# A change to a kernel

A Trainium2 kernel in raw Bass. Each change is traced through the code before it is run; then its result is given, and at the end why.

## The inputs

From the reference program:

~~~python
kernel_name = 'mk_adaln_ffn_d1_seqx_r2_033c92'
~~~

The reference program's inputs, by name, type and shape:

~~~text
x: float32 [32, 128, 2048]
condB_codebook: float32 [32]
L0_cond_weight: float32 [2048, 2048]
L0_cond_scale_log: float32 [2048, 16, 1]
L0_cond_lora_A: float32 [64, 2048]
L0_cond_lora_B: float32 [2048, 64]
L0_ffn_W_base: float32 [2048, 2048]
L0_ffn_b_base: float32 [2048]
L0_ffn_A_w: float32 [16, 2048]
L0_ffn_B_w: float32 [2048, 16]
L0_ffn_router_w: float32 [8, 2048]
L0_ffn_cores: float32 [8, 16, 16]
~~~

## The kernel

This version passes the check below.

~~~python
import numpy as np
from contextlib import ExitStack
import concourse.bass as bass
import concourse.mybir as mybir
F32 = mybir.dt.float32
F32R = mybir.dt.float32r
I32 = mybir.dt.int32
U8 = mybir.dt.uint8
ALU = mybir.AluOpType
ACT = mybir.ActivationFunctionType
AXX = mybir.AxisListType.X
D = 2048
H = D // 2
NB = 16
NQ = 2 * NB
NT = 32
NE = 8
NR = 16
XW = NE + NR
DX = D + XW
NC = 32
NJ = NC - 1
NP = 6
NV = NJ - NP
SPARE_AT = (0, 3, 9, 13, 17, 21)
CUT = (0, 384, 768, 1152, 1664, DX)
NCH = 5
GROW = float(2.0 ** 100)
FULL = 255.0
GROUP = (2, 3, 4, 4, 3)
NG = len(GROUP)
FIRST = tuple(sum(GROUP[:g]) for g in range(NG + 1))
GC_BEFORE = tuple(NCH * sum(n - 1 for n in GROUP[1:max(g, 1)]) for g in range(NG))
LAST = NG - 1
N0 = GROUP[0]
NMAX = max(GROUP)
LOOK0, LOOK = 1, 2
RAW = 2 * NMAX + 3
HIGH = 2 * NMAX
NM = 3
NS = NB * NCH
RING = 6
AHEAD = 3
ACT_CHUNKS, DVE_CHUNKS = (0, 2), (1, 3, 4)
PER_SLOT = tuple(len(range(p, NT, 3)) for p in range(3))
PER_RING = tuple(len(range(r, NS, RING)) for r in range(RING))
HOME = (2, 2, 0, 0, 1, 1)
RELEASED = (NS - 4, NS - 2, NS)
DIRECT = 4
QUAD = ((1, 4), (5, 4), (9, 4), (13, 3))
NDELTA = 16 * len(QUAD)
COMPUTE = (
    "es", "bk", "pd", "dl", "wg", "n", "neg", "mk", "mp", "ac", "tm", "pp", "cl", "ws", "we", "wh", "wl",
    "row", "g0", "hi", "lo", "used", "gc", "gh", "gl", "xh", "xl", "mc", "ea", "ed",
    "bw0", "bshi", "bs", "cr0", "s1", "s0", "m4", "mf", "m5", "e4", "ef", "e5",
    "mx", "nm", "ex", "sm", "rc", "pr", "z", "pz", "zt", "pm", "mh", "ml",
)
LOADS = (
    "sl", "lb", "cb", "id", "lf", "la0", "la1", "ds0", "ds1", "dq0", "dq1", *(f"w{r}" for r in range(RAW)), "r0", "r1", "r2",
    *(f"k{r}" for r in range(RING)), "x0", "x1", "x2", "pi0", "pi1", "pi2", "po0", "po1", "po2", "os0", "os1", "os2",
    "bw", "bb", "cr",
)
def group_of(b):
    return next(g for g in range(NG) if FIRST[g] <= b < FIRST[g + 1])
def units(q):
    for j in range(NV):
        yield ("unit", q, j)
        if j == 8 and q not in (2 * b for b in FIRST):
            yield ("split", q - 1)
    yield ("effect", q)
def startup():
    for q in range(2 * N0 + LOOK0):
        for j in range(NV):
            yield ("unit", q, j)
            if j == 7 and 0 < q <= 2 * N0:
                yield ("rows", q - 1)
            if j == 4 and 3 <= q <= 2 * N0 and q % 2:
                yield ("rows_out", (q - 3) // 2)
            if j == 12 and q == 2 * N0:
                yield ("x_first", 0)
        yield ("effect", q)
    yield ("rows_out", N0 - 1)
def weights_of(g, ahead):
    late = [ev for ev in ahead if ev[0] == "split"]
    ahead = [ev for ev in ahead if ev[0] != "split"]
    done = 0
    for s in range(NS):
        yield ("slot", g, s)
        if s % NB == NB - 1:
            yield ("chunk_out", g, s // NB)
        if s == NS - 10:
            yield ("x_first", g)
        goal = max(done, min(len(ahead), len(ahead) * (s + 1) // (NS - 6)))
        yield from ahead[done:goal]
        done = goal
    yield from late
def tokens_of(g, rest):
    done = 0
    for t in range(NT):
        for c in range(NCH):
            yield ("chunk", g, t, c)
            goal = max(done, min(len(rest), len(rest) * (NCH * t + c + 1) // (NT * NCH - 10)))
            yield from rest[done:goal]
            done = goal
    yield ("split", 2 * FIRST[g + 2] - 1)
    yield ("close", g)
def last_tokens():
    for t in range(-1, NT):
        yield ("step", t)
        if t + 1 < NT:
            yield ("route", t + 1)
        if t < 0:
            yield ("turn", 0)
            yield ("mix", 0)
            continue
        for c in range(NCH - 1):
            yield ("last", t, c)
            if c == 1 and t + 1 < NT:
                yield ("turn", t + 1)
            if c == 2 and t + 1 < NT:
                yield ("mix", t + 1)
        yield ("rest", t)
def walk():
    yield from startup()
    ready = 2 * N0 + LOOK0
    for g in range(NG):
        if g:
            ready = 2 * FIRST[g + 1] + (LOOK if g < LAST else 0)
            yield from weights_of(g, [ev for q in range(2 * FIRST[g + 1], ready) for ev in units(q)])
        if g < LAST:
            yield from tokens_of(g, [ev for q in range(ready, 2 * FIRST[g + 2]) for ev in units(q)])
    yield from last_tokens()
class Room:
    def __init__(self, nc, ctx):
        self.nc = nc
        self.top = -(-nc.sbuf_base // 32) * 32
        raw = [self.space(H * 4) for _ in range(RAW)]
        self.wr = [self.put(f"wr{r}", at, H) for r, at in enumerate(raw)]
        self.wl = [self.put(f"wl{r}", at, H, F32R) for r, at in enumerate(raw)]
        self.wh = [self.take(f"wh{r}", H, F32R) for r in range(HIGH)]
        self.gh = [self.take(f"gh{k}", DX, F32R) for k in range(NMAX)]
        at_gh, at_gl = self.top - DX * 4, self.top + (NMAX - 1) * DX * 4
        self.gl = [self.take(f"gl{k}", DX, F32R) for k in range(NMAX)]
        self.la = [self.put(f"la{k}", at_gh + 2048 * k, 512) for k in range(2)]
        self.lf = self.put("lf", at_gh + 4096, 128)
        self.ds = [self.put(f"ds{k}", at_gl + 4096 * k, H) for k in range(2)]
        at_x = [self.space(NMAX * 512) for _ in range(3)]
        self.xw = [self.put(f"xw{p}", at, NMAX * 128) for p, at in enumerate(at_x)]
        self.xl = [self.put(f"xl{p}", at, NMAX * 128, F32R) for p, at in enumerate(at_x)]
        self.xh = [self.take(f"xh{p}", NMAX * 128, F32R) for p in range(3)]
        at_p = [self.space(DX * 4) for _ in range(3)]
        self.part = [self.put(f"part{p}", at, DX) for p, at in enumerate(at_p)]
        self.rows = [self.put(f"rows{p}", at, DX) for p, at in enumerate(at_p)]
        at_k = [at_p[HOME[r]] + (r % 2) * 4096 for r in range(RING)]
        self.kw = [self.put(f"kw{r}", at, 512) for r, at in enumerate(at_k)]
        self.kl = [self.put(f"kl{r}", at, 512, F32R) for r, at in enumerate(at_k)]
        self.kh = [self.put(f"kh{r}", at + 2048, 512, F32R) for r, at in enumerate(at_k)]
        at_dl = self.top
        self.dl = [self.take(f"dl{k}", H) for k in range(2)]
        at_pp = self.top
        self.pp = self.take("pp", H)
        self.tm = self.take("tm", H)
        self.mk = [self.take(f"mk{k}", H, U8) for k in range(NM)]
        self.mp = [self.take(f"mp{k}", H, U8) for k in range(2)]
        at_lb = self.top
        self.lb = self.take("lb", H)
        self.sc = self.take("sc", NB * NB)
        self.rs = self.take("rs", NB * NB)
        self.idn = self.take("idn", 128)
        self.cb = self.take("cb", NC)
        self.cn = self.take("cn", NC)
        self.u = self.take("u", NC + 1)
        self.th = self.take("th", NJ)
        self.bj = self.take("bj", NJ)
        self.dj = self.take("dj", NJ)
        self.sm = self.take("sm", 2)
        assert self.top <= nc.sbuf_usable_end
        self.tmp = self.put("tmp", at_x[0], 1536)
        self.bw = self.put("bw", at_dl, D)
        self.bs = self.put("bs", at_pp, D, F32R, 96)
        self.sa = [self.put(f"sa{k}", at_lb + 512 * k, 128, F32R, 96) for k in range(3)]
        self.z = self.put("z", at_lb + 1536, 128)
        self.zt = self.put("zt", at_lb + 2048, 128)
        self.cr = self.put("cr", at_lb + 2560, 96)
        self.ex = self.put("ex", at_lb + 2944, NE)
        self.pe = self.put("pe", at_lb + 2976, NE)
        self.st = self.put("st", at_lb + 3008, 4)
        def bank(name, n=1):
            return ctx.enter_context(nc.psum_tensor(name, [128, n * 512], F32))[:]
        self.acc = bank("acc", 2)
        self.pd = bank("pd")
        self.m = [bank(f"m{c}") for c in range(NCH)]
        self.pz, self.pm, self.p5 = self.acc[:, 0:512], self.acc[:, 512:1024], self.pd
    def put(self, name, at, n, dtype=F32, rows=128):
        return self.nc.alloc_sbuf_tensor_at(name, [rows, n], dtype, offset=at)[:]
    def space(self, size):
        at = self.top
        self.top += -(-size // 32) * 32
        return at
    def take(self, name, n, dtype=F32):
        return self.put(name, self.space(n * (1 if dtype is U8 else 4)), n, dtype)
def grouped(t, a):
    return t.rearrange("p (a i) -> p a i", a=a)
def per_group(t, g0, n):
    return t[:, g0:g0 + n].unsqueeze(2).to_broadcast([128, n, 128])
def width(c):
    return CUT[c + 1] - CUT[c]
def cols(c):
    return slice(CUT[c], CUT[c + 1])
def k_landed(g, s):
    return 16 * ((g - 1) * PER_RING[s % RING] + s // RING + 1)
def slot_round(g, t):
    return 16 * (g * PER_SLOT[t % 3] + t // 3 + 1)
def wait_consumed(e, S, q):
    g = group_of(q // 2)
    if g == 0:
        e.wait_ge(S["row"], NB * (q // 2 + 1))
    else:
        e.wait_ge(S["used"], NS * g)
def wait_evacuated(e, S, g, t, c):
    if g == 0 and c in ACT_CHUNKS:
        e.wait_ge(S["ea"], len(ACT_CHUNKS) * t + ACT_CHUNKS.index(c) + 1)
    elif g == 0:
        e.wait_ge(S["ed"], len(DVE_CHUNKS) * t + DVE_CHUNKS.index(c) + 1)
    else:
        e.wait_ge(S["ed"], len(DVE_CHUNKS) * NT + NCH * NT * (g - 1) + NCH * t + c + 1)
def delta_places():
    places = {(0, 1): ("direct", 2), (0, 3): ("direct", 3)}
    places.update({(0, 5 + n): ("delta", n) for n in range(16)})
    late = [(q, j) for q in range(2 * N0 + 1, NQ) for j in (3, 9, 15, 21)]
    places.update({at: ("delta", 16 + n) for n, at in zip(range(NDELTA - 16), late)})
    return places
DELTA_AT = delta_places()
def raw_of(q):
    return q % RAW
def high_of(q):
    return q % HIGH
LOG2E, LN2H, LN2L = 1.4426950408889634, 0.693359375, -2.12194440054690581e-4
EXP = (1.0 / 40320, 1.0 / 5040, 1.0 / 720, 1.0 / 120, 1.0 / 24, 1.0 / 6, 0.5, 1.0, 1.0)
def scale_steps(e, R, S):
    s, kf, r, p2 = R.tmp[:, 0:256], R.tmp[:, 256:512], R.tmp[:, 512:768], R.tmp[:, 768:1024]
    k1, k2 = R.tmp[:, 1024:1280].bitcast(I32), R.tmp[:, 1280:1536].bitcast(I32)
    es = S["es"]
    e.wait_ge(S["sl"], 16)
    yield e.tensor_scalar(s, R.sc, 100.0, -110.0, ALU.min, ALU.max).then_inc(es, 1)
    e.wait_ge(es, 1)
    yield e.tensor_scalar(k2, s, LOG2E, None, ALU.mult).then_inc(es, 1)
    e.wait_ge(es, 2)
    yield e.tensor_copy(kf, k2).then_inc(es, 1)
    e.wait_ge(es, 3)
    yield e.scalar_tensor_tensor(r, kf, -LN2H, s, ALU.mult, ALU.add).then_inc(es, 1)
    e.wait_ge(es, 4)
    yield e.scalar_tensor_tensor(r, kf, -LN2L, r, ALU.mult, ALU.add).then_inc(es, 1)
    e.wait_ge(es, 5)
    yield e.tensor_scalar(p2, r, EXP[0], EXP[1], ALU.mult, ALU.add).then_inc(es, 1)
    e.wait_ge(es, 6)
    yield e.tensor_tensor(p2, p2, r, ALU.mult).then_inc(es, 1)
    for n, c in enumerate(EXP[2:-1]):
        e.wait_ge(es, 7 + n)
        yield e.scalar_tensor_tensor(p2, p2, c, r, ALU.add, ALU.mult).then_inc(es, 1)
    e.wait_ge(es, 13)
    yield e.tensor_scalar(p2, p2, EXP[-1], None, ALU.add).then_inc(es, 1)
    e.wait_ge(es, 14)
    yield e.tensor_scalar(k1, k2, 1, None, ALU.arith_shift_right).then_inc(es, 1)
    e.wait_ge(es, 15)
    yield e.tensor_tensor(k2, k2, k1, ALU.subtract).then_inc(es, 1)
    for n, k in enumerate((k1, k2)):
        e.wait_ge(es, 16 + 2 * n)
        yield e.tensor_scalar(k, k, 127.0, None, ALU.add).then_inc(es, 1)
        e.wait_ge(es, 17 + 2 * n)
        yield e.tensor_scalar(k, k, 23, None, ALU.logical_shift_left).then_inc(es, 1)
    e.wait_ge(es, 20)
    yield e.tensor_tensor(p2, p2, R.tmp[:, 1024:1280], ALU.mult).then_inc(es, 1)
    e.wait_ge(es, 21)
    yield e.tensor_tensor(R.sc, p2, R.tmp[:, 1280:1536], ALU.mult).then_inc(es, 1)
    e.wait_ge(es, 22)
    yield e.reciprocal(R.rs[:, 0:NB], R.sc[:, 0:NB]).then_inc(es, 1)
    yield e.reciprocal(R.rs[:, NB:], R.sc[:, NB:]).then_inc(es, 1)
SCALE_FIRST, SCALE_READY = 23, 24
def book_steps(e, R, S):
    cb, cn, th, dj, sm, u = R.cb, R.cn, R.th, R.dj, R.sm, R.u
    bk = S["bk"]
    e.wait_ge(S["cb"], 16)
    yield e.tensor_scalar(cn, cb, -1.0, None, ALU.mult).then_inc(bk, 1)
    e.wait_ge(bk, 1)
    yield e.tensor_tensor(cn, cn, cb, ALU.max).then_inc(bk, 1)
    e.wait_ge(bk, 2)
    yield e.tensor_reduce(sm[:, 0:1], cn, AXX, ALU.max).then_inc(bk, 1)
    e.wait_ge(bk, 3)
    yield e.tensor_scalar(sm[:, 0:1], sm[:, 0:1], 1e-8, None, ALU.max).then_inc(bk, 1)
    e.wait_ge(bk, 4)
    yield e.reciprocal(sm[:, 1:2], sm[:, 0:1]).then_inc(bk, 1)
    e.wait_ge(bk, 5)
    yield e.tensor_scalar(cn, cb, sm[:, 1:2], None, ALU.mult).then_inc(bk, 1)
    e.wait_ge(bk, 6)
    yield e.tensor_tensor(th, cn[:, 0:NJ], cn[:, 1:NC], ALU.add).then_inc(bk, 1)
    e.wait_ge(bk, 7)
    yield e.tensor_scalar(th, th, 0.5, None, ALU.mult).then_inc(bk, 1)
    yield e.tensor_tensor(dj, cn[:, 1:NC], cn[:, 0:NJ], ALU.subtract).then_inc(bk, 1)
    e.wait_ge(bk, 9)
    yield e.tensor_scalar(dj, dj, 1.0 / FULL, None, ALU.mult).then_inc(bk, 1)
    yield e.memset(u[:, 0:1], -3e38).then_inc(bk, 1)
    yield e.memset(u[:, NC:NC + 1], 3e38).then_inc(bk, 1)
    for n, g in enumerate((16, 8, 4, 2, 1)):
        m = NC // (2 * g)
        e0, e1 = g, g + 2 * g * (m - 1) + 1
        e.wait_ge(bk, 12 + 2 * n)
        yield e.tensor_tensor(u[:, e0:e1:2 * g], th[:, e0 - 1:e1 - 1:2 * g], u[:, e0 - g:e1 - g:2 * g],
                              ALU.max).then_inc(bk, 1)
        e.wait_ge(bk, 13 + 2 * n)
        yield e.tensor_tensor(u[:, e0:e1:2 * g], u[:, e0:e1:2 * g], u[:, e0 + g:e1 + g:2 * g],
                              ALU.min).then_inc(bk, 1)
    e.wait_ge(bk, 22)
    yield e.tensor_scalar(R.bj, u[:, 1:NC], -GROW, None, ALU.mult).then_inc(bk, 1)
BOOK_READY = 23
def sync_program(e, R, S, io, part, delta, out):
    def raw(q):
        b, h = q // 2, q % 2
        if q >= RAW:
            wait_consumed(e, S, q - RAW)
        e.dma_start(R.wr[raw_of(q)], io["w"][b][:, h * H:(h + 1) * H]).then_inc(S[f"w{raw_of(q)}"], 16)
    def lora(Q):
        first, n = QUAD[Q]
        if Q >= 2:
            e.wait_ge(S["pd"], DIRECT + 16 * (Q - 1))
        e.dma_start(R.la[Q % 2][:, 0:128 * n], io["la"][:, 128 * first:128 * (first + n)]).then_inc(S[f"la{Q % 2}"], 16)
    def delta_out(n):
        ot, p = n % 16, n // 2 % 2
        first, many = QUAD[n // 16]
        e.wait_ge(S["dl"], DIRECT + n + 1)
        e.dma_start(delta[first:first + many, :, (ot - 1) * 128:(ot + 1) * 128].rearrange("b p i -> p b i"),
                    R.ds[p][:, 0:256 * many].rearrange("p (b i) -> p b i", b=many)).then_inc(S[f"ds{p}"], 16)
    def delta_in(q):
        b, h = q // 2, q % 2
        pairs = 8 * ((b - 1) // 4) + 4 * h + 4
        for p in range(2):
            e.wait_ge(S[f"ds{p}"], 16 * (pairs // 2))
        e.wait_ge(S["we"], q - 1)
        e.dma_start(R.dl[q % 2], delta[b, :, h * H:(h + 1) * H]).then_inc(S[f"dq{q % 2}"], 16)
    def row(r):
        if r >= 3:
            e.wait_ge(S["row"], r - 2)
        e.dma_start(R.rows[r % 3], io["wb"][r % NB]).then_inc(S[f"r{r % 3}"], 16)
    def weight(g, s):
        r, c, t = s % RING, s // NB, s % NB
        if s >= RING:
            e.wait_ge(S["used"], NS * (g - 1) + s - RING + 1)
        else:
            p = HOME[r]
            e.wait_ge(S[f"po{p}"], 16 * g * PER_SLOT[p])
        e.dma_start(R.kw[r][:, 0:width(c)], io["wb"][t][:, cols(c)]).then_inc(S[f"k{r}"], 16)
    def load_x(g, t):
        if t >= 3 and g < LAST:
            e.wait_ge(S["mc"], NCH * (NT * g + t - 2))
        elif t >= 3:
            e.wait_ge(S["mf"], 4 * (t - 2))
        elif g:
            e.wait_ge(S["mc"], NCH * NT * g)
        a, n = FIRST[g] * 128, GROUP[g] * 128
        e.dma_start(R.xw[t % 3][:, 0:n], io["x"][t][:, a:a + n]).then_inc(S[f"x{t % 3}"], 16)
    def load_part(g, t):
        if t < 3:
            e.wait_ge(S["used"], NS * (g - 1) + RELEASED[t])
        elif g < LAST:
            e.wait_ge(S[f"po{t % 3}"], slot_round(g, t - 3))
        else:
            e.wait_ge(S[f"os{t % 3}"], 16 * (t // 3))
        e.dma_start(R.part[t % 3], part[t]).then_inc(S[f"pi{t % 3}"], 16)
    def store_part(g, t):
        for c in range(NCH):
            wait_evacuated(e, S, g, t, c)
        e.dma_start(part[t], R.part[t % 3]).then_inc(S[f"po{t % 3}"], 16)
    def store_out(t):
        e.wait_ge(S["ef"], 4 * t + 4)
        e.wait_ge(S["e5"], t + 1)
        e.dma_start(out[t], R.part[t % 3][:, 0:D]).then_inc(S[f"os{t % 3}"], 16)
    e.dma_start(R.sc, io["sl"]).then_inc(S["sl"], 16)
    e.dma_start(R.lb, io["lb"]).then_inc(S["lb"], 16)
    e.dma_start(R.lf, io["la"][:, 0:128]).then_inc(S["lf"], 16)
    e.dma_start(R.cb, io["cb"].partition_broadcast(128)).then_inc(S["cb"], 16)
    raw(0)
    raw(1)
    lora(0)
    e.dma_start(R.idn, io["id"]).then_inc(S["id"], 16)
    for q in range(2, 2 * N0 + 1):
        raw(q)
    for r in range(3):
        row(r)
    lora(1)
    for ev in walk():
        what, at = ev[0], ev[1:]
        if what == "unit":
            q, j = at
            if j == 0 and 2 * N0 < q + 1 < NQ:
                raw(q + 1)
            if at in DELTA_AT:
                kind, n = DELTA_AT[at]
                if kind == "delta" and n % 2:
                    delta_out(n)
                if kind == "delta" and n % 16 == 15 and n // 16 + 2 < len(QUAD):
                    lora(n // 16 + 2)
            if j == 5 and 1 <= q < NQ - 1:
                delta_in(q + 1)
            if at == (1, 12):
                e.wait_ge(S["es"], SCALE_READY)
                load_x(0, 0)
                load_x(0, 1)
        elif what == "rows":
            for r in range(8 * at[0] + 3, min(8 * at[0] + 11, NB * N0)):
                row(r)
        elif what == "slot":
            g, s = at
            if s + RING < NS:
                weight(g, s + RING)
            if s == NS - 20:
                load_x(g, 0)
                load_x(g, 1)
            if s == NS - 5:
                load_part(g, 0)
            if s == NS - 3:
                load_part(g, 1)
            if s == NS - 1:
                load_part(g, 2)
        elif what == "chunk":
            g, t, c = at
            if c == 0:
                if t + 2 < NT:
                    load_x(g, t + 2)
                if t:
                    store_part(g, t - 1)
            if c == 3 and g and t and t + 2 < NT:
                load_part(g, t + 2)
            if t == NT - 1 and c == 1:
                for s in range(4):
                    weight(g + 1, s)
        elif what == "close":
            store_part(at[0], NT - 1)
            weight(at[0] + 1, 4)
            weight(at[0] + 1, 5)
        elif what == "split" and at[0] == NQ - 1:
            e.wait_ge(S["bw0"], 1)
            for k in (0, 32, 64):
                e.dma_start(R.bw[k:k + NR, :], io["bw"]).then_inc(S["bw"], 16)
            for k in (0, 64):
                e.dma_start(R.bw[k + NR:k + NR + 1, :], io["b"]).then_inc(S["bb"], 16)
            e.wait_ge(S["cr0"], 1)
            for k in (0, 32, 64):
                e.dma_start(R.cr[:, k:k + NR], io["cores"]).then_inc(S["cr"], 16)
        elif what == "step":
            t = at[0]
            if 0 <= t < NT - 2:
                load_x(LAST, t + 2)
            if t >= 1:
                store_out(t - 1)
        elif what == "last" and at[1] == 2 and 1 <= at[0] < NT - 2:
            load_part(LAST, at[0] + 2)
    store_out(NT - 1)
    for p in range(3):
        e.wait_ge(S[f"os{p}"], 16 * PER_SLOT[p])
def tensor_program(e, R, S):
    def direct(h, r):
        if h == r == 0:
            e.wait_ge(S["lb"], 16)
            e.wait_ge(S["lf"], 16)
        else:
            e.wait_ge(S["dl"], 2 * h + r)
        for k in range(4):
            ot = (4 * r + k) * 128
            done = e.matmul(R.pd[:, k * 128:(k + 1) * 128], R.lb[64 * h:64 * h + 64, ot:ot + 128],
                            R.lf[64 * h:64 * h + 64, :], start=True, stop=True)
        done.then_inc(S["pd"], 1)
    def delta(n):
        Q, h, ot = n // 16, n % 16 // 8, n % 8 * 128
        if n % 16 == 0:
            e.wait_ge(S[f"la{Q % 2}"], 16 * (Q // 2 + 1))
        e.wait_ge(S["dl"], DIRECT + n)
        w = 128 * QUAD[Q][1]
        e.matmul(R.pd[:, 0:w], R.lb[64 * h:64 * h + 64, ot:ot + 128], R.la[Q % 2][64 * h:64 * h + 64, 0:w],
                 start=True, stop=True).then_inc(S["pd"], 1)
    def own(b, c):
        return CUT[c] <= b * 128 < CUT[c + 1]
    def one(bank, b, c):
        o = b * 128 - CUT[c]
        return e.matmul(bank[:, o:o + 128], R.idn, R.idn, start=False, stop=True)
    def rows(q):
        b, h = q // 2, q % 2
        e.wait_ge(S["we"], q + 1)
        for t in range(8 * h, 8 * h + 8):
            r = NB * b + t
            e.wait_ge(S[f"r{r % 3}"], 16 * (r // 3 + 1))
            for c in range(NCH):
                if t == 0 and b:
                    e.wait_ge(S["lo"], NCH * (b - 1) + c + 1)
                done = e.matmul(R.m[c][:, 0:width(c)], R.wr[raw_of(q)][:, (t % 8) * 128:(t % 8 + 1) * 128],
                                R.rows[r % 3][:, cols(c)], start=t == 0, stop=t == NB - 1 and not own(b, c))
            done.then_inc(S["row"], 1)
        if h:
            if b == 0:
                e.wait_ge(S["id"], 16)
            one(R.m[next(c for c in range(NCH) if own(b, c))], b,
                next(c for c in range(NCH) if own(b, c))).then_inc(S["g0"], 1)
    def slot(g, s):
        c, t, n = s // NB, s % NB, GROUP[g]
        if s == 0:
            e.wait_ge(S["wl"], 2 * FIRST[g + 1] - 2 * N0)
        e.wait_ge(S["gl"], NS * (g - 1) + s + 1)
        h, w = t // 8, width(c)
        for i in range(n):
            b, v = FIRST[g] + i, c * n + i
            q = 2 * b + h
            bank = R.m[v % NCH]
            if t == 0:
                if v < NCH:
                    wait_evacuated(e, S, g - 1, NT - 1, v)
                else:
                    e.wait_ge(S["lo"], NCH * FIRST[g] + v - NCH + 1)
            at = slice((t % 8) * 128, (t % 8 + 1) * 128)
            high, low = R.wh[high_of(q)][:, at], R.wl[raw_of(q)][:, at]
            kh, kl = R.kh[s % RING][:, 0:w], R.kl[s % RING][:, 0:w]
            e.matmul(bank[:, 0:w], high, kh, start=t == 0, stop=False)
            e.matmul(bank[:, 0:w], high, kl, start=False, stop=False)
            done = e.matmul(bank[:, 0:w], low, kh, start=False, stop=t == NB - 1 and not own(b, c))
            if t == NB - 1 and own(b, c):
                done = one(bank, b, c)
            if i == n - 1:
                done.then_inc(S["used"], 1)
            elif t == NB - 1:
                done.then_inc(S["gc"], 1)
    def product(g, t, c, stop):
        n, w = GROUP[g], width(c)
        for k in range(n):
            at = slice(k * 128, (k + 1) * 128)
            xh, xl = R.xh[t % 3][:, at], R.xl[t % 3][:, at]
            gh, gl = R.gh[k][:, cols(c)], R.gl[k][:, cols(c)]
            e.matmul(R.m[c][:, 0:w], xh, gh, start=k == 0, stop=False)
            e.matmul(R.m[c][:, 0:w], xh, gl, start=False, stop=False)
            done = e.matmul(R.m[c][:, 0:w], xl, gh, start=False, stop=stop and k == n - 1)
        return done
    def ready(g, t, c):
        if t == 0:
            n = GROUP[g]
            if g == 0:
                e.wait_ge(S["lo"], NCH * (n - 1) + c + 1)
            else:
                e.wait_ge(S["lo"], NCH * FIRST[g] + max(NCH * (n - 1) + c, c * n + n - 1) + 1)
    def chunk(g, t, c):
        if c == 0:
            e.wait_ge(S["xl"], NT * g + t + 1)
        ready(g, t, c)
        if t:
            wait_evacuated(e, S, g, t - 1, c)
        product(g, t, c, True).then_inc(S["mc"], 1)
    def route(t):
        e.wait_ge(S["xl"], NT * LAST + t + 1)
        ready(LAST, t, NCH - 1)
        if t:
            e.wait_ge(S["e4"], t)
        product(LAST, t, NCH - 1, True).then_inc(S["m4"], 1)
    def low(bank, t, c, start):
        c0, c1 = CUT[c], min(CUT[c + 1], D)
        return e.matmul(bank[:, 0:c1 - c0], R.sa[t % 3], R.bs[:, c0:c1], start=start, stop=True)
    def last(t, c):
        ready(LAST, t, c)
        if t:
            e.wait_ge(S["ef"], 4 * (t - 1) + c + 1)
        product(LAST, t, c, False)
        if c == 0:
            e.wait_ge(S["ml"], t + 1)
            if t == 0:
                e.wait_ge(S["bs"], 1)
        low(R.m[c], t, c, False).then_inc(S["mf"], 1)
    def rest(t):
        if t:
            e.wait_ge(S["e5"], t)
        else:
            e.wait_ge(S["dl"], DIRECT + NDELTA)
        low(R.p5, t, NCH - 1, True).then_inc(S["m5"], 1)
    def turn(t):
        e.wait_ge(S["z"], t + 1)
        if t:
            e.wait_ge(S["zt"], t)
        else:
            e.wait_ge(S["cl"], NQ)
        e.transpose(R.pz[:, 0:128], R.z, R.idn).then_inc(S["pz"], 1)
    def mix(t):
        e.wait_ge(S["zt"], t + 1)
        if t:
            e.wait_ge(S["ml"], t)
        else:
            e.wait_ge(S["cr"], 48)
        e.matmul(R.pm[0:96, 0:128], R.cr, R.zt, start=True, stop=True).then_inc(S["pm"], 1)
    direct(0, 0)
    direct(0, 1)
    for ev in walk():
        what, at = ev[0], ev[1:]
        if what == "unit":
            q, j = at
            if at in DELTA_AT:
                kind, n = DELTA_AT[at]
                if kind == "direct":
                    direct(n // 2, n % 2)
                else:
                    delta(n)
        elif what == "rows":
            rows(*at)
        elif what == "slot":
            slot(*at)
        elif what == "chunk":
            chunk(*at)
        elif what == "route":
            route(*at)
        elif what == "turn":
            turn(*at)
        elif what == "mix":
            mix(*at)
        elif what == "last":
            last(*at)
        elif what == "rest":
            rest(*at)
def scalar_program(e, R, S):
    def direct(h, r):
        e.wait_ge(S["pd"], 2 * h + r + 1)
        e.activation(R.dl[h][:, r * 512:(r + 1) * 512], R.pd, ACT.Copy, scale=0.5).then_inc(S["dl"], 1)
    def delta(n):
        p, ot, many = n // 2 % 2, n % 2 * 128, QUAD[n // 16][1]
        e.wait_ge(S["pd"], DIRECT + n + 1)
        if n >= 4 and n % 2 == 0:
            e.wait_ge(S[f"ds{p}"], 16 * (n // 4))
        e.activation(R.ds[p][:, 0:256 * many].rearrange("p (b i) -> p b i", b=many)[:, :, ot:ot + 128],
                     R.pd[:, 0:128 * many].rearrange("p (b i) -> p b i", b=many), ACT.Copy,
                     scale=0.5).then_inc(S["dl"], 1)
    def unit(q, j):
        k, w = NV * q + j, R.wr[raw_of(q)]
        if j == 0:
            e.wait_ge(S["n"], q + 1)
            if q == 0:
                e.wait_ge(S["bk"], BOOK_READY)
        if k >= NM:
            e.wait_ge(S["ac"], k - NM + 1)
        e.activation(R.mk[k % NM], w, ACT.Identity, bias=R.bj[:, j:j + 1], scale=GROW).then_inc(S["mk"], 1)
        if j == 1:
            if q:
                e.wait_ge(S["cl"], q)
            e.activation(R.acc, w, ACT.Copy, scale=-1.0).then_inc(S["neg"], 1)
        if j in SPARE_AT:
            i = SPARE_AT.index(j)
            k = NP * q + i
            if k >= 2:
                e.wait_ge(S["tm"], k - 1)
            e.activation(R.mp[k % 2], w, ACT.Identity, bias=R.bj[:, NV + i:NV + i + 1], scale=GROW).then_inc(S["mp"], 1)
    def split(q):
        e.wait_ge(S["we"], q + 1)
        if q - HIGH >= 2 * N0:
            wait_consumed(e, S, q - HIGH)
        e.activation(R.wh[high_of(q)], R.wr[raw_of(q)], ACT.Copy).then_inc(S["wh"], 1)
    def weight(g, s):
        r, w = s % RING, width(s // NB)
        e.wait_ge(S[f"k{r}"], k_landed(g, s))
        e.activation(R.kh[r][:, 0:w], R.kw[r][:, 0:w], ACT.Copy).then_inc(S["gh"], 1)
    def rows_out(b):
        e.wait_ge(S["g0"], b + 1)
        for c in range(NCH):
            e.activation(R.gh[b][:, cols(c)], R.m[c][:, 0:width(c)], ACT.Copy).then_inc(S["hi"], 1)
    def chunk_out(g, c):
        n = GROUP[g]
        for i in range(n):
            v = c * n + i
            if i < n - 1:
                e.wait_ge(S["gc"], GC_BEFORE[g] + c * (n - 1) + i + 1)
            else:
                e.wait_ge(S["used"], NS * (g - 1) + NB * (c + 1))
            e.activation(R.gh[i][:, cols(c)], R.m[v % NCH][:, 0:width(c)], ACT.Copy).then_inc(S["hi"], 1)
    def split_x(g, t):
        n = GROUP[g] * 128
        e.wait_ge(S[f"x{t % 3}"], slot_round(g, t))
        e.activation(R.xh[t % 3][:, 0:n], R.xw[t % 3][:, 0:n], ACT.Copy).then_inc(S["xh"], 1)
    def evacuate(t, c):
        if t >= 3 and c == ACT_CHUNKS[0]:
            e.wait_ge(S[f"po{t % 3}"], slot_round(0, t - 3))
        e.wait_ge(S["mc"], NCH * t + c + 1)
        e.activation(R.part[t % 3][:, cols(c)], R.m[c][:, 0:width(c)], ACT.Copy).then_inc(S["ea"], 1)
    def low_weights():
        e.wait_ge(S["bw"], 48)
        e.wait_ge(S["bb"], 32)
        e.wait_ge(S["cl"], NQ)
        e.wait_ge(S["pp"], NP * NQ)
        e.activation(R.bs, R.bw[0:96, :], ACT.Copy).then_inc(S["bshi"], 1)
    def exps(t):
        e.wait_ge(S["nm"], t + 1)
        e.activation(R.ex, R.part[t % 3][:, D + NR:DX], ACT.Exp, bias=R.st[:, 1:2], scale=1.0).then_inc(S["ex"], 1)
    def turn(t):
        e.wait_ge(S["pz"], t + 1)
        if t:
            e.wait_ge(S["pm"], t)
        e.activation(R.zt, R.pz[:, 0:128], ACT.Copy).then_inc(S["zt"], 1)
    def mix(t):
        e.wait_ge(S["pm"], t + 1)
        if t == 0:
            e.wait_ge(S["s0"], 3)
        if t >= 3:
            e.wait_ge(S["m5"], t - 2)
        for k in (0, 32, 64):
            e.activation(R.sa[t % 3][k:k + NR, :], R.pm[k:k + NR, 0:128], ACT.Copy).then_inc(S["mh"], 1)
    direct(0, 0)
    direct(0, 1)
    for ev in walk():
        what, at = ev[0], ev[1:]
        if what == "unit":
            q, j = at
            unit(q, j)
            if at in DELTA_AT:
                kind, n = DELTA_AT[at]
                if kind == "direct":
                    direct(n // 2, n % 2)
                else:
                    delta(n)
        elif what == "rows_out":
            rows_out(*at)
        elif what == "split":
            split(*at)
        elif what == "slot":
            g, s = at
            if s + AHEAD < NS:
                weight(g, s + AHEAD)
            if g == LAST and s == 20:
                low_weights()
        elif what == "chunk_out":
            chunk_out(*at)
        elif what == "x_first":
            split_x(at[0], 0)
            if at[0] == LAST:
                split_x(LAST, 1)
        elif what == "chunk":
            g, t, c = at
            if c == 0 and t + 1 < NT:
                split_x(g, t + 1)
            if g == 0 and (c - 1) in ACT_CHUNKS:
                evacuate(t, c - 1)
            if t == NT - 1 and c == 3:
                weight(g + 1, 0)
                weight(g + 1, 1)
        elif what == "close":
            weight(at[0] + 1, 2)
        elif what == "route":
            exps(*at)
        elif what == "turn":
            turn(*at)
        elif what == "mix":
            mix(*at)
        elif what == "last":
            t, c = at
            if c == 2 and t + 2 < NT:
                split_x(LAST, t + 2)
def vector_program(e, R, S):
    scales, book = scale_steps(e, R, S), book_steps(e, R, S)
    for _ in range(max(SCALE_READY, BOOK_READY)):
        next(scales, None)
        next(book, None)
    def unit(q, j):
        k = NV * q + j
        e.wait_ge(S["mk"], k + 1)
        if j == 0:
            e.wait_ge(S["neg"], q + 1)
        else:
            e.wait_ge(S["ac"], k)
        e.scalar_tensor_tensor(R.acc, R.mk[k % NM], R.dj[:, j:j + 1], R.acc, ALU.mult, ALU.add).then_inc(S["ac"], 1)
        if j == NV - 1:
            e.wait_ge(S["ac"], k + 1)
            e.wait_ge(S["pp"], NP * (q + 1))
            e.scalar_tensor_tensor(R.wr[raw_of(q)], R.acc, R.cn[:, 0:1], R.pp, ALU.add, ALU.add).then_inc(S["cl"], 1)
    def low_part(k, c, bank, count):
        e.wait_ge(S["hi"], count)
        e.tensor_tensor(R.gl[k][:, cols(c)], bank[:, 0:width(c)], R.gh[k][:, cols(c)].bitcast(F32),
                        ALU.subtract).then_inc(S["lo"], 1)
    def evacuate(g, t, c):
        p = R.part[t % 3][:, cols(c)]
        if g == 0 and c in DVE_CHUNKS:
            if t >= 3 and c == DVE_CHUNKS[0]:
                e.wait_ge(S[f"po{t % 3}"], slot_round(0, t - 3))
            e.wait_ge(S["mc"], NCH * t + c + 1)
            e.tensor_copy(p, R.m[c][:, 0:width(c)]).then_inc(S["ed"], 1)
        elif g:
            if c == 0:
                e.wait_ge(S[f"pi{t % 3}"], slot_round(g - 1, t))
            e.wait_ge(S["mc"], NCH * (NT * g + t) + c + 1)
            e.tensor_tensor(p, R.m[c][:, 0:width(c)], p, ALU.add).then_inc(S["ed"], 1)
    def weight(g, s):
        r, w = s % RING, width(s // NB)
        e.wait_ge(S["gh"], NS * (g - 1) + s + 1)
        e.tensor_tensor(R.kl[r][:, 0:w], R.kw[r][:, 0:w], R.kh[r][:, 0:w].bitcast(F32),
                        ALU.subtract).then_inc(S["gl"], 1)
    def route(t):
        p, st = R.part[t % 3], R.st
        e.wait_ge(S[f"pi{t % 3}"], slot_round(LAST - 1, t))
        e.wait_ge(S["m4"], t + 1)
        e.tensor_tensor(p[:, cols(NCH - 1)], R.m[NCH - 1][:, 0:width(NCH - 1)], p[:, cols(NCH - 1)],
                        ALU.add).then_inc(S["e4"], 1)
        e.wait_ge(S["e4"], t + 1)
        e.tensor_reduce(st[:, 0:1], p[:, D + NR:DX], AXX, ALU.max).then_inc(S["mx"], 1)
        e.wait_ge(S["mx"], t + 1)
        e.tensor_scalar(st[:, 1:2], st[:, 0:1], -1.0, None, ALU.mult).then_inc(S["nm"], 1)
        e.wait_ge(S["ex"], t + 1)
        e.tensor_reduce(st[:, 2:3], R.ex, AXX, ALU.add).then_inc(S["sm"], 1)
        e.wait_ge(S["sm"], t + 1)
        e.reciprocal(st[:, 3:4], st[:, 2:3]).then_inc(S["rc"], 1)
        e.wait_ge(S["rc"], t + 1)
        e.tensor_scalar(R.pe, R.ex, st[:, 3:4], 2.0, ALU.mult, ALU.mult).then_inc(S["pr"], 1)
        e.wait_ge(S["pr"], t + 1)
        if t:
            e.wait_ge(S["pz"], t)
        e.tensor_tensor(R.z.rearrange("p (a r) -> p a r", a=NE), R.pe.unsqueeze(2).to_broadcast([128, NE, NR]),
                        p[:, D:D + NR].unsqueeze(1).to_broadcast([128, NE, NR]), ALU.mult).then_inc(S["z"], 1)
    def mix(t):
        sa = R.sa[t % 3][32:32 + NR, :]
        e.wait_ge(S["mh"], 3 * t + 3)
        e.tensor_tensor(sa, R.pm[32:32 + NR, 0:128], sa.bitcast(F32), ALU.subtract).then_inc(S["ml"], 1)
    def finish(t, c):
        p = R.part[t % 3][:, cols(c)]
        e.wait_ge(S["mf"], 4 * t + c + 1)
        e.tensor_tensor(p, R.m[c][:, 0:width(c)], p, ALU.add).then_inc(S["ef"], 1)
    def rest(t):
        p = R.part[t % 3][:, CUT[NCH - 1]:D]
        e.wait_ge(S["m5"], t + 1)
        e.tensor_tensor(p, R.p5[:, 0:D - CUT[NCH - 1]], p, ALU.add).then_inc(S["e5"], 1)
    for ev in walk():
        what, at = ev[0], ev[1:]
        if what == "unit":
            unit(*at)
        elif what == "rows_out":
            for c in range(NCH):
                low_part(at[0], c, R.m[c], NCH * at[0] + c + 1)
        elif what == "chunk_out":
            g, c = at
            n = GROUP[g]
            for i in range(n):
                low_part(i, c, R.m[(c * n + i) % NCH], NCH * FIRST[g] + c * n + i + 1)
        elif what == "chunk":
            g, t, c = at
            if c:
                evacuate(g, t, c - 1)
            elif t:
                evacuate(g, t - 1, NCH - 1)
            if t == NT - 1 and c == 3:
                weight(g + 1, 0)
                weight(g + 1, 1)
        elif what == "close":
            evacuate(at[0], NT - 1, NCH - 1)
            weight(at[0] + 1, 2)
        elif what == "split" and at[0] == NQ - 1:
            e.wait_ge(S["we"], NQ)
            e.memset(R.bw, 0.0).then_inc(S["bw0"], 1)
            e.wait_ge(S["pd"], DIRECT + NDELTA)
            e.memset(R.cr, 0.0).then_inc(S["cr0"], 1)
        elif what == "slot":
            g, s = at
            if s + AHEAD < NS:
                weight(g, s + AHEAD)
            if at == (LAST, 20):
                e.wait_ge(S["bshi"], 1)
                e.tensor_tensor(R.bs[64:96, :], R.bw[64:96, :], R.bs[64:96, :].bitcast(F32),
                                ALU.subtract).then_inc(S["bs"], 1)
        elif what == "route":
            route(*at)
        elif what == "mix":
            mix(*at)
        elif what == "last":
            t, c = at
            if c:
                finish(t, c - 1)
        elif what == "rest":
            finish(at[0], NCH - 2)
            rest(*at)
def gpsimd_program(e, R, S):
    def normalise(q):
        w, d = R.wr[raw_of(q)], R.dl[q % 2]
        e.wait_ge(S[f"w{raw_of(q)}"], 16 * (q // RAW + 1))
        for r in range(2):
            part = slice(512 * r, 512 * r + 512)
            if q < 2:
                e.wait_ge(S["dl"], 2 * q + r + 1)
            elif r == 0:
                e.wait_ge(S[f"dq{q % 2}"], 16 * (q // 2))
            e.tensor_tensor(w[:, part], w[:, part], d[:, part], ALU.add).then_inc(S["wg"], 1)
        e.wait_ge(S["wg"], 2 * q + 2)
        e.wait_ge(S["es"], SCALE_FIRST if q < 2 else SCALE_READY)
        e.tensor_tensor(grouped(w, 8), grouped(w, 8), per_group(R.rs, 8 * q, 8), ALU.mult).then_inc(S["n"], 1)
    def spare(q, i):
        k = NP * q + i
        w = R.wr[raw_of(q)]
        e.wait_ge(S["mp"], k + 1)
        if k == 0:
            e.wait_ge(S["bk"], BOOK_READY)
            e.wait_ge(S["n"], 1)
        else:
            e.wait_ge(S["pp"], k)
        e.tensor_scalar(R.tm, R.mp[k % 2], R.dj[:, NV + i:NV + i + 1], 0.0, ALU.mult, ALU.add).then_inc(S["tm"], 1)
        if i == 0 and q:
            e.wait_ge(S["cl"], q)
        e.wait_ge(S["tm"], k + 1)
        e.tensor_tensor(R.pp, R.pp if i else w, R.tm, ALU.add).then_inc(S["pp"], 1)
    def effective(q):
        w = R.wr[raw_of(q)]
        e.wait_ge(S["cl"], q + 1)
        e.tensor_tensor(grouped(w, 8), grouped(w, 8), per_group(R.sc, 8 * q, 8), ALU.mult).then_inc(S["ws"], 1)
        e.wait_ge(S["ws"], q + 1)
        e.tensor_tensor(w, w, R.dl[q % 2], ALU.add).then_inc(S["we"], 1)
    def split(q):
        e.wait_ge(S["wh"], q - 2 * N0 + 1)
        e.tensor_tensor(R.wl[raw_of(q)], R.wr[raw_of(q)], R.wh[high_of(q)].bitcast(F32),
                        ALU.subtract).then_inc(S["wl"], 1)
    def split_x(g, t):
        n = GROUP[g] * 128
        e.wait_ge(S["xh"], NT * g + t + 1)
        e.tensor_tensor(R.xl[t % 3][:, 0:n], R.xw[t % 3][:, 0:n], R.xh[t % 3][:, 0:n].bitcast(F32),
                        ALU.subtract).then_inc(S["xl"], 1)
    def clear():
        e.wait_ge(S["pd"], DIRECT + NDELTA)
        for k in range(3):
            e.memset(R.sa[k].bitcast(F32), 1.0).then_inc(S["s1"], 1)
        e.wait_ge(S["s1"], 3)
        for k in range(3):
            e.memset(R.sa[k][32:64, :].bitcast(F32), 0.0).then_inc(S["s0"], 1)
            e.wait_ge(S["s0"], k + 1)
    normalise(0)
    for ev in walk():
        what, at = ev[0], ev[1:]
        if what == "unit":
            q, j = at
            if j in SPARE_AT:
                spare(q, SPARE_AT.index(j))
            if j == 9 and q + 1 < NQ:
                normalise(q + 1)
        elif what == "effect":
            effective(*at)
        elif what == "split":
            split(*at)
        elif what == "slot":
            if at == (LAST, 20):
                clear()
        elif what == "x_first":
            split_x(at[0], 0)
            if at[0] == LAST:
                split_x(LAST, 1)
        elif what == "chunk":
            g, t, c = at
            if c == 0 and t + 1 < NT:
                split_x(g, t + 1)
        elif what == "last":
            t, c = at
            if c == 2 and t + 2 < NT:
                split_x(LAST, t + 2)
def build(nc, io, out):
    part = nc.dram_tensor("part", [NT, 128, DX], F32, kind="Internal").ap()
    delta = nc.dram_tensor("delta", [NB, 128, D], F32, kind="Internal").ap()
    with ExitStack() as ctx:
        R = Room(nc, ctx)
        S = {name: ctx.enter_context(nc.semaphore(f"s_{name}")) for name in COMPUTE}
        S.update({name: ctx.enter_context(nc.semaphore(f"d_{name}")) for name in LOADS})
        with nc.Block() as block:
            @block.sync
            def _(e):
                sync_program(e, R, S, io, part, delta, out)
            @block.scalar
            def _(e):
                scalar_program(e, R, S)
            @block.vector
            def _(e):
                vector_program(e, R, S)
            @block.gpsimd
            def _(e):
                gpsimd_program(e, R, S)
            @block.tensor
            def _(e):
                tensor_program(e, R, S)
def kernel(x, condB_codebook, L0_cond_weight, L0_cond_scale_log, L0_cond_lora_A, L0_cond_lora_B, L0_ffn_W_base,
           L0_ffn_b_base, L0_ffn_A_w, L0_ffn_B_w, L0_ffn_router_w, L0_ffn_cores):
    import concourse.bacc as bacc
    from concourse.bass_utils import run_bass_kernel_spmd
    def lay(a):
        return np.ascontiguousarray(a)
    x = np.asarray(x)
    wide = np.concatenate([np.asarray(L0_ffn_W_base), np.asarray(L0_ffn_A_w), np.asarray(L0_ffn_router_w)], axis=0)
    la = np.asarray(L0_cond_lora_A)
    arrays = {
        "x": lay(x.reshape(NT, 128, NB, 128).transpose(0, 3, 2, 1).reshape(NT, 128, D)),
        "w": lay(np.asarray(L0_cond_weight).reshape(NB, 128, NB, 128).transpose(2, 1, 0, 3).reshape(NB, 128, D)),
        "sl": lay(np.asarray(L0_cond_scale_log).reshape(NB, 128, NB).transpose(1, 2, 0).reshape(128, NB * NB)),
        "lb": lay(np.asarray(L0_cond_lora_B).reshape(2, 1024, 64).transpose(0, 2, 1).reshape(128, 1024)),
        "la": lay(np.concatenate([la, la], axis=0)),
        "wb": lay(wide.T.reshape(NB, 128, DX)),
        "cores": lay(np.asarray(L0_ffn_cores).reshape(128, NR)),
        "bw": lay(np.asarray(L0_ffn_B_w).T),
        "b": lay(np.asarray(L0_ffn_b_base).reshape(1, D)),
        "cb": lay(np.asarray(condB_codebook)),
        "id": np.eye(128, dtype=np.float32),
    }
    nc = bacc.Bacc("TRN2", target_bir_lowering=False, num_devices=1)
    io = {k: nc.dram_tensor(f"in_{k}", a.shape, F32, kind="ExternalInput").ap() for k, a in arrays.items()}
    out = nc.dram_tensor("out", [NT, 128, D], F32, kind="ExternalOutput").ap()
    build(nc, io, out)
    r = run_bass_kernel_spmd(nc, [{f"in_{k}": a for k, a in arrays.items()}], core_ids=[0])
    return r.results[0]["out"].reshape(32, 128, D)
~~~

## The check

Each version is built for the chip and then run in the instruction-level simulator with its race detector on. The run must end, and the outputs must be finite and agree with the reference within bounds. A version can fail by a data race, a semaphore race, a deadlock, NaN or inf, wrong values, a read of memory that it has not written, or a refusal by the build. The simulator fills memory that was never written with NaN and refuses most reads of bytes that still belong to an earlier tile.

## Change 1, to the kernel above

~~~diff
--- before.py
+++ after.py
@@ -20,21 +20,23 @@
 DX = D + XW
 NC = 32
 NJ = NC - 1
-NP = 6
+NP = 7
 NV = NJ - NP
-SPARE_AT = (0, 3, 9, 13, 17, 21)
+SPARE_AT = (0, 3, 6, 10, 13, 16, 19)
+NORM_AT, SPLIT_AT = 8, 11
 CUT = (0, 384, 768, 1152, 1664, DX)
 NCH = 5
 GROW = float(2.0 ** 100)
 FULL = 255.0
-GROUP = (2, 3, 4, 4, 3)
+GROUP = (3, 3, 3, 3, 4)
 NG = len(GROUP)
 FIRST = tuple(sum(GROUP[:g]) for g in range(NG + 1))
 GC_BEFORE = tuple(NCH * sum(n - 1 for n in GROUP[1:max(g, 1)]) for g in range(NG))
 LAST = NG - 1
 N0 = GROUP[0]
 NMAX = max(GROUP)
-LOOK0, LOOK = 1, 2
+LOOK0 = 1
+UNTIL_TOKENS, UNTIL_WEIGHTS = (13, 19, 25, 32), (0, 15, 21, 27, 32)
 RAW = 2 * NMAX + 3
 HIGH = 2 * NMAX
 NM = 3
@@ -62,12 +64,6 @@
 )
 def group_of(b):
     return next(g for g in range(NG) if FIRST[g] <= b < FIRST[g + 1])
-def units(q):
-    for j in range(NV):
-        yield ("unit", q, j)
-        if j == 8 and q not in (2 * b for b in FIRST):
-            yield ("split", q - 1)
-    yield ("effect", q)
 def startup():
     for q in range(2 * N0 + LOOK0):
         for j in range(NV):
@@ -80,29 +76,45 @@
                 yield ("x_first", 0)
         yield ("effect", q)
     yield ("rows_out", N0 - 1)
-def weights_of(g, ahead):
-    late = [ev for ev in ahead if ev[0] == "split"]
-    ahead = [ev for ev in ahead if ev[0] != "split"]
-    done = 0
+class Background:
+    def __init__(self):
+        self.q, self.j, self.split = 2 * N0 + LOOK0, 0, 2 * N0
+    def level(self, consumed):
+        yield ("unit", self.q, self.j)
+        if self.j == SPLIT_AT:
+            yield from self.splits(self.q, consumed)
+        self.j += 1
+        if self.j == NV:
+            yield ("effect", self.q)
+            self.q, self.j = self.q + 1, 0
+    def splits(self, until, consumed):
+        while self.split < until and self.split - HIGH < consumed:
+            yield ("split", self.split)
+            self.split += 1
+    def levels(self, until, share, consumed):
+        left = NV * (until - self.q) - self.j
+        for _ in range(max(0, left - int(self.total * (1 - share)))):
+            yield from self.level(consumed)
+    def begin(self, until):
+        self.total = NV * (until - self.q) - self.j
+def weights_of(g, back):
+    until = UNTIL_WEIGHTS[g]
+    back.begin(until)
     for s in range(NS):
         yield ("slot", g, s)
         if s % NB == NB - 1:
             yield ("chunk_out", g, s // NB)
         if s == NS - 10:
             yield ("x_first", g)
-        goal = max(done, min(len(ahead), len(ahead) * (s + 1) // (NS - 6)))
-        yield from ahead[done:goal]
-        done = goal
-    yield from late
-def tokens_of(g, rest):
-    done = 0
+        yield from back.levels(until, min(1.0, (s + 1) / (NS - 6)), 2 * FIRST[g])
+def tokens_of(g, back):
+    until = UNTIL_TOKENS[g]
+    back.begin(until)
     for t in range(NT):
         for c in range(NCH):
             yield ("chunk", g, t, c)
-            goal = max(done, min(len(rest), len(rest) * (NCH * t + c + 1) // (NT * NCH - 10)))
-            yield from rest[done:goal]
-            done = goal
-    yield ("split", 2 * FIRST[g + 2] - 1)
+            yield from back.levels(until, min(1.0, (NCH * t + c + 1) / (NT * NCH - 10)), 2 * FIRST[g + 1])
+    yield from back.splits(2 * FIRST[g + 2], 2 * FIRST[g + 1])
     yield ("close", g)
 def last_tokens():
     for t in range(-1, NT):
@@ -122,13 +134,12 @@
         yield ("rest", t)
 def walk():
     yield from startup()
-    ready = 2 * N0 + LOOK0
+    back = Background()
     for g in range(NG):
         if g:
-            ready = 2 * FIRST[g + 1] + (LOOK if g < LAST else 0)
-            yield from weights_of(g, [ev for q in range(2 * FIRST[g + 1], ready) for ev in units(q)])
+            yield from weights_of(g, back)
         if g < LAST:
-            yield from tokens_of(g, [ev for q in range(ready, 2 * FIRST[g + 2]) for ev in units(q)])
+            yield from tokens_of(g, back)
     yield from last_tokens()
 class Room:
     def __init__(self, nc, ctx):
@@ -227,7 +238,8 @@
 def delta_places():
     places = {(0, 1): ("direct", 2), (0, 3): ("direct", 3)}
     places.update({(0, 5 + n): ("delta", n) for n in range(16)})
-    late = [(q, j) for q in range(2 * N0 + 1, NQ) for j in (3, 9, 15, 21)]
+    busy = 2 * N0 + 1
+    late = [(q, j) for q in range(busy, NQ) for j in (range(1, NV, 3) if q <= busy + 1 else (3, 9, 15, 21))]
     places.update({at: ("delta", 16 + n) for n, at in zip(range(NDELTA - 16), late)})
     return places
 DELTA_AT = delta_places()
@@ -426,10 +438,10 @@
             if c == 0:
                 if t + 2 < NT:
                     load_x(g, t + 2)
+                if g and 2 <= t < NT - 1:
+                    load_part(g, t + 1)
                 if t:
                     store_part(g, t - 1)
-            if c == 3 and g and t and t + 2 < NT:
-                load_part(g, t + 2)
             if t == NT - 1 and c == 1:
                 for s in range(4):
                     weight(g + 1, s)
@@ -928,7 +940,7 @@
             q, j = at
             if j in SPARE_AT:
                 spare(q, SPARE_AT.index(j))
-            if j == 9 and q + 1 < NQ:
+            if j == NORM_AT and q + 1 < NQ:
                 normalise(q + 1)
         elif what == "effect":
             effective(*at)
~~~

### Trace

**1. Hunks in order.**
- Constants: `NP` 6→7, so `NV` 25→24. `SPARE_AT` has seven entries, with `NORM_AT, SPLIT_AT = 8, 11`. `GROUP` becomes (3,3,3,3,4), so `FIRST`=(0,3,6,9,12,16), `N0`=3, `NMAX`=4, `RAW`=11, `HIGH`=8. `LOOK` is replaced by `UNTIL_TOKENS` and `UNTIL_WEIGHTS`.
- `units` is removed.
- `Background`, `weights_of`, `tokens_of`: a new order of unit, effect and split events. Touches `wr`/`wl`/`wh`, `w*`, `wh`, `wl`, `we`, `used`, `row`.
- `walk`: one `Background` per call.
- `delta_places`: denser places at q=7,8. Touches `pd`, `dl`, `ds*`, `la*`, `dq*`.
- `sync_program`: `load_part` moved from c==3 to c==0. Touches `part`, `pi*`, `po*`.
- `gpsimd_program`: `normalise` at j==8.

**2. Constants.** Is every threshold used once? `unit` uses columns 0..23 and the spares use `NV + i` = 24..30, so all 31 columns of `bj` and `dj` are covered. The last spare sits at j=19. The vector waits `S["pp"], NP * (q + 1)` at j=23, which is 7 for q=0 and 224 for q=31; seven `pp` increments per q match. `mp[k % 2]` is rewritten after `e.wait_ge(S["tm"], k - 1)`, so spare k-2 has read it. `tm` is rewritten only after `pp` ≥ k. `NMAX`, `RAW` and `HIGH` keep their old values, so no SBUF size changes.

**3. Unit schedule.** Startup covers q=0..6, and `Background` starts at q=7, split=6. Tokens 0 run 7..12 (144 levels over 150 chunks); weights 1 run 13,14; tokens 1 run 15..18; weights 2 run 19,20; tokens 2 run 21..24; weights 3 run 25,26; tokens 3 run 27..31. In weights 4 `begin(32)` gives total 0, so nothing is issued. Does each phase finish? Once share is 1.0, `int(self.total * 0)` is 0 and all remaining levels are emitted: from s=73, and from chunk count 150. No unit is lost.

**4. Raw slots.** Can `raw(q+1)` at (q,0) wait for an event later in the walk? `raw(7)` takes free slot 7. `raw(13)` at (12,0) waits consumed(2): `row` ≥ 32. `raw(15)` in weights 1 waits consumed(4): `row` ≥ 48. `raw(17)` in tokens 1 waits consumed(6): `used` ≥ 80, all slots of group 1, already walked. `raw(21)` in weights 2 waits consumed(10), group 1. `raw(27)` in weights 3 waits consumed(16): b=8, group 2, `used` ≥ 160. `raw(31)` in tokens 3 waits consumed(20): group 3, 240. Every wait points backwards, and each sits on the matmul that last reads the slot. MATMULs complete in program order, as the Trainium skill's TensorE page states, so earlier reads are covered too.

**5. Splits.** Does an early split overwrite a `wh` slot still in use? Tokens 0 give splits 6..11 (slots 6,7,0..3). Weights 1, consumed=6, give 12 at (13,11) and 13 at (14,11): slots 4,5, never used before. Split 14 would fail `14 - 8 < 6`, so it is not emitted there. Split 14 comes in tokens 1 and waits `wait_consumed(6)`, `used` ≥ 80. Weights 2 emit 18,19 (slots 2,3) while the tensor reads 12..17 (slots 4..7,0,1); their waits are consumed(10), consumed(11), both group 1. Weights 3 emit 24,25 (slots 0,1) against 18..23 (slots 2..7). Tokens 3 emit 26..30 and the closing `back.splits(32, 24)` emits 31, so the `at[0] == NQ - 1` branches run once. Splits are sequential, so `S["wl"], 2 * FIRST[g + 1] - 2 * N0` is 6, 12, 18, 26, met before each group. Each split q follows `effect` q in the walk, so its `we` wait points backwards.

**6. Startup with N0=3.** `rows_out(0)` at (3,4) follows `rows(1)` at (2,7). `rows(2)` at (3,7) waits `lo` for b=0, just supplied. `rows_out(1)` comes at (5,4) before `rows(4)`; `rows(5)` at (6,7); the last `rows_out(2)` closes. Sync loads rows up to `min(51, 48)`. `gh[0..2]` are written, clear of `la` and `lf`, which lie over `gh[3]`.

**7. Delta timing.** Could `delta_in` wait for a later `delta_out`? Entries n=16..23 fall at q=7, j=1,4,…,22; n=24..31 at q=8; n=32..63, four per q, at q=9..16. `delta_in(10)` at (9,5) needs 12 pairs, n ≤ 23: done. `delta_in(11)` at (10,5) needs n ≤ 31: done. `delta_in(18)` at (17,5) needs n ≤ 39, done by q=10. `delta_in(26)` needs n ≤ 55, done by q=14. `lora(3)` at (8,22) waits `pd` ≥ 36. On `ds`, scalar delta(20) waits `ds0` ≥ 80, the fifth store on p=0, issued at (7,4). The next store on that p follows this wait through `dl`, so one DMA per semaphore is in flight and no partial count is ambiguous.

**8. Overlay of gh[3] and gl[3].** The last group is now the only one with n=4. `la`, `lf` and `ds` lie there and finish by q=16. The sync wait for all 32 pairs in `delta_in(31)` reaches the vector through `dq`, `normalise`, `n` and later the scalar's `mk`, before group 4's `gl[3]` write. Tensor reads of `la` precede the slot matmuls that the scalar waits on.

**9. PSUM rotation.** For n=3, v=3c+i. v=5 waits `lo` of v=0 from `chunk_out` 0, emitted after slot 15 and before slot 16. For n=4, v=4c+i and v-5 always belongs to an earlier chunk. `GC_BEFORE` is 0,10,20,30 for g=1..4, matching two `gc` per chunk. `ready(LAST,0,4)` takes max(19,19)+1=20, all low parts. x columns for the last group are 1536..2047, in range.

**10. `load_part`.** At (t,0), t=2..30, loads 3..31 are issued, the same set as before. Load t+1 waits `po` for store t-2, issued at (t-1,0); it does not need store t-1, issued just after it. The vector reads the slot at (t+1,1) behind `pi`. The removed c==3 line took only its own wait, which lives inside `load_part`.

**11. `normalise` at j=8.** `normalise(1)` at (0,8) needs `dl` ≥ 4, from `direct` at (0,1) and (0,3). Others need `dq`, issued at (q,5), and `raw`, at (q,0) or earlier. Both precede j=8.

**12. Weighing.** No fault was found. The riskiest new access is the early split into `wh` during a weights phase, closed by `self.split - HIGH < consumed` together with `wait_consumed(e, S, q - HIGH)`. The next riskiest is the delta schedule, closed by the `range(1, NV, 3)` places. The forecast is that the version passes, with some doubt left over the many shifted orders.

Verdict before the run: it passes the check (chance of passing: 88 in 100).

### Result

The version passed the check. It also gave the right result on a Trainium2 chip.

## Why change 1 passed

A near version deadlocked:

~~~text
DeadlockException: Deadlock detected!
simulate(): machine quiescent with 9 timeline(s) still parked — deadlock:
  Core 0: SP waits for an instruction of its own.
  Core 0: SP is stuck at I-496 (EventSemaphore, just before kernel.py:341): d_ds0 (Sem160) is 112 and must be >= 128. SP I-507 (DMACopy, kernel.py:333) would add 16, but comes 6 instructions after this wait, on the same engine; 8 more instructions would add to it.
  Core 0: ACT is stuck at I-3443 (Activation, kernel.py:672): d_x1 (Sem185) is 112 and must be >= 128. SP I-499 (DMACopy, kernel.py:362) would add 16, but comes 2 instructions after I-496, where SP is stuck; 47 more instructions would add to it.
[cut]
~~~

From that version to this one (the hunks that bear on the fault; 16 others are left out):

~~~diff
--- before.py
+++ after.py
@@ -228,5 +239,6 @@
     places = {(0, 1): ("direct", 2), (0, 3): ("direct", 3)}
     places.update({(0, 5 + n): ("delta", n) for n in range(16)})
-    late = [(q, j) for q in range(2 * N0 + 1, NQ) for j in (3, 9, 15, 21)]
+    busy = 2 * N0 + 1
+    late = [(q, j) for q in range(busy, NQ) for j in (range(1, NV, 3) if q <= busy + 1 else (3, 9, 15, 21))]
     places.update({at: ("delta", 16 + n) for n, at in zip(range(NDELTA - 16), late)})
     return places
~~~

The tightest place is `delta_in`, which SP runs in order: the wait for `ds0`/`ds1` must follow, on the same queue, every `delta_out` it counts. `delta_in(11)` at (10,5) has b=5, h=1, so `pairs` is 16 and each `ds` must reach 128: all stores up to n=31.

With `N0` = 3, late entries start at q=7. The near version, whose `GROUP` is not printed but whose count of 112 fits `N0` = 3, placed four per q at `(3, 9, 15, 21)`: n=16..19 at q=7, 20..23 at q=8, 24..27 at q=9, n=28 at (10,3), n=29 at (10,9). At (10,5), 14 pairs were stored, seven on `ds0`, which is 112. The missing store stands at (10,9), behind the wait: "d_ds0 (Sem160) is 112 and must be >= 128", with I-507 "on the same engine". The wait being `delta_in(11)` is recounted, not named. ACT's wait on `d_x1` only follows, since its load is queued behind SP.

Here `range(1, NV, 3) if q <= busy + 1` gives eight places at q=7 and at q=8, so n=31 falls at (8,22). Four per q suffices from q=9: n=39 at q=10, while `delta_in(18)` needs it at (17,5). The original kernel kept the four-per-q line safely because `N0` = 2 started it at q=5, putting n=31 at (8,21). The rule comes from the code and the message.

The trace in hindsight. The forecast was right. Step 7 decided it: it compared four `delta_in` thresholds with the last `delta_out` placed before them, and `delta_in(11)` with n ≤ 31 is exactly the wait at which the near version stopped. Step 12 ranked the `wh` splits as riskier and the delta places second; the run of the near version points to the second. Recounted numbers hold in the raw slots, splits, `gc` and `part` rounds. Step 4 is loose where it says that each wait sits on the matmul that last reads the slot: for the even q that it lists, `row` and `used` are counted to the last matmuls of the block or group, which come after that read, so the wait is only stricter. The simulator pass settles its doubt over the shifted orders for the simulator; the chip run separately gave the right result.

To carry over. When a change shifts the start of a schedule of stores but leaves the queue's waits for them at fixed places, count for each wait how many stores the same in-order engine has issued before it; a store placed after its own wait deadlocks.
